# A change to a kernel

A Trainium2 kernel in raw Bass for eight cores. Each change is traced through the code before it is run; then its result is given, and at the end why.

## The inputs

From the reference program:

~~~python
kernel_name = 'mk_decoder_preln_d1_seqx_r8_63e151'
~~~

The reference program's inputs, by name, type and shape, before any split over the cores:

~~~text
x: float32 [4, 256, 256]
itok_BxS_13_99985: int32 [4, 256]
ctx_2048: float32 [4, 256, 256]
L0_attn_Wq: float32 [256, 512]
L0_attn_Wk: float32 [256, 128]
L0_attn_Wv: float32 [256, 128]
L0_attn_Wo: float32 [512, 256]
L0_attn_lambda_q1: float32 [16]
L0_attn_lambda_k1: float32 [16]
L0_attn_lambda_q2: float32 [16]
L0_attn_lambda_k2: float32 [16]
L0_attn_gn_w: float32 [512]
L0_attn_gn_b: float32 [512]
L0_ffn_router_w: float32 [8, 256]
L0_ffn_gate_w: float32 [8, 256, 176]
L0_ffn_up_w: float32 [8, 256, 176]
L0_ffn_down_w: float32 [8, 176, 256]
L0_ffn_s_gate_w: float32 [256, 352]
L0_ffn_s_gate_b: float32 [352]
L0_ffn_s_up_w: float32 [256, 352]
L0_ffn_s_up_b: float32 [352]
L0_ffn_s_down_w: float32 [352, 256]
L0_ffn_s_down_b: float32 [256]
~~~

## The kernel

This version passes the check below. Parts that the changes do not touch are left out, as marked.

~~~python
from contextlib import ExitStack
import numpy as np
import concourse.bass as bass
from concourse import mybir
F32 = mybir.dt.float32
F32R = mybir.dt.float32r
BF16 = mybir.dt.bfloat16
I32 = mybir.dt.int32
U32 = mybir.dt.uint32
ALU = mybir.AluOpType
ACT = mybir.ActivationFunctionType
AX_X = mybir.AxisListType.X
NCORES = 8
P = 128
NB, T, D = 4, 256, 256
NT, ND = T // P, D // P
H, KV, DH = 16, 4, 16
REP = H // KV
VW = 2 * DH
QC, KC = H * VW, KV * VW
NG = KV
NU = 2 * NG
LAMBDA_INIT = 0.2
EPS = 1e-5
E1, VOCAB = 4, 12500
E2, INNER = 8, 176
SI = 2 * INNER
HID = E2 * INNER + SI
NCH = (HID + P - 1) // P
LAST = HID - (NCH - 1) * P
MASKED = -1.0e30
C_ID, C_BLK, C_MASK = 0, P, 2 * P
C_COS, C_SIN = 3 * P, 3 * P + NT * DH
C_IOTA = C_SIN + NT * DH
C_OWN0, C_OWN1 = C_IOTA + E2, C_IOTA + E2 + 1
C_EPS, C_HALF, C_PLUS_HALF = C_OWN1 + 1, C_OWN1 + 2, C_OWN1 + 3
C_SIGN = C_PLUS_HALF + 1
NCONST = C_SIGN + 2
S_GNW, S_GNB, S_LAM, NSMALL = 0, NG, 2 * NG, 2 * NG + 4 * DH
QA = REP * VW
QB = QC - QA
HGROUPS = [(11, 3), (0, 4), (4, 4), (8, 3)]
NSPLIT = len(HGROUPS) - 1
def build(nc, a, out):
    ctx = ExitStack()
    with ctx:
        def sb(name, shape, dt=F32):
            return ctx.enter_context(nc.sbuf_tensor(name, shape, dt))
        def sem(name):
            return ctx.enter_context(nc.semaphore(name))
        wo = sb("wo", [P, NG, D + 1])
        ct = sb("ct", [P, ND, E1, D + 1])
        row_sum = sb("row_sum", [P, 1 + NG + ND * E1])
        sgu = sb("sgu", [P, ND, SI + E2 + SI])
        gu = sb("gu", [P, E2, ND, 2 * INNER])
        dn = sb("dn", [P, NCH, D])
        bias_in, bias = sb("bias_in", [3, 2, 2 * SI]), sb("bias", [1, D])
        const = sb("const", [P, NCONST])
        small = sb("small", [P, NSMALL])
        ident = const[:, C_ID:C_ID + P]
        ident_r = sb("ident_r", [P, P], F32R)
        ident_b = sb("ident_b", [P, P], BF16)
# ... lines 63 to 70 left out
        nmax = sb("nmax", [P, 2, NT, REP])
        sums, inv = sb("sums", [P, 2, NT, 2, REP]), sb("inv", [P, 2, NT, 2, REP])
        ratio = sb("ratio", [P, 2, NT, REP])
        ao = sb("ao", [P, NG, T])
        own_part = sb("own_part", [P, NG, NT, P])
        own = sb("own", [P, NG, P])
        y = sb("y", [P, NG, P])
        gstat, gmv = sb("gstat", [P, NG, 6]), sb("gmv", [P, NG, 2])
        gtmp = sb("gtmp", [P, 4, NG])
        x_own = sb("x_own", [P, D + 1])
        tok = sb("tok", [P, P], I32)
        reached, routed, half_routed = sb("reached", [P, E1 - 1, P]), sb("routed", [P, E1, P]), sb("half_routed", [P, E1, P])
        xb = sb("xb", [P, 2, D + 1])
        stat_b, mv_b, rstd_b = sb("stat_b", [P, 2, 6]), sb("mv_b", [P, 2, 2]), sb("rstd_b", [P, 2])
        half_b, half_sq = sb("half_b", [P, 2]), sb("half_sq", [P, 2])
        xc = sb("xc", [P, 2, D])
        xnt = sb("xnt", [P, 2, ND, P], F32R)
        std, std_parts, std_rows = sb("std", [P, 1]), sb("std_parts", [P, 3], F32R), sb("std_rows", [3, P], F32R)
        bias_rows = sb("bias_rows", [3, 2 * SI], F32R)
        rt = sb("rt", [P, 8, 8])
        top_i = sb("top_i", [P, 8], U32)
        comb = sb("comb", [P, E2])
        result = sb("result", [P, D])
        passed = sb("passed", [P, 64])
        with ExitStack() as attention:
            def sb_a(name, shape, dt=F32):
                return attention.enter_context(nc.sbuf_tensor(name, shape, dt))
            qt, kt = sb_a("qt", [P, H, T], F32R), sb_a("kt", [P, 2, KV, T], F32R)
            stack_q = sb_a("stack_q", [P, NT, H, 2, 4, DH], F32R)
            stack_k = sb_a("stack_k", [P, NT, KV, 2, 4, DH], F32R)
            x_in, xt, wqkv = sb_a("x_in", [P, NT, D]), sb_a("xt", [P, ND, T]), sb_a("wqkv", [P, ND, QC + 2 * KC])
            table = sb_a("table", [P, 2, NT, KC])
            rope, qk = sb_a("rope", [P, 2, NT, QC + KC]), sb_a("qk", [P, NT, QC + KC])
            probs = sb_a("probs", [P, 2, 2, REP * (T + P)])
            scale_t, diff_t = sb_a("scale_t", [P, NT, REP, P]), sb_a("diff_t", [P, 3, REP * P])
            v = sb_a("v", [P, NT, KC])
        n_whole = HGROUPS[NSPLIT][1]
        w_shape = ("gu", [P, E2, ND, 2 * INNER]), ("sgu", [P, ND, SI + E2 + SI]), ("dn", [P, NCH - n_whole, D])
        (gu_hi, sgu_hi, dn_hi), (gu_lo, sgu_lo, dn_lo) = (
            [sb(name + k, shape, F32R) for name, shape in w_shape] for k in ("_hi", "_lo"))
        gate_t, gate_a, hid = sb("gate_t", [P, HID]), sb("gate_a", [P, HID]), sb("hid", [P, HID])
        ht, ht_whole = sb("ht", [P, 2, NCH - n_whole, P], F32R), sb("ht_whole", [P, n_whole, P])
        xm = gate_t[:, 0:ND * E1 * P].rearrange("p (c e t) -> p c e t", c=ND, e=E1)
        hm = gate_a[:, 0:ND * E1 * P].rearrange("p (c e t) -> p c e t", c=ND, e=E1)
        z_tanh, z_sq, zh = (hid[:, k * D:(k + 1) * D] for k in range(3))
        bank = ctx.enter_context(nc.psum_tensor("bank", [P, 8, 512], F32))
        s_x, s_const, s_wk, s_wq, s_wv, s_small, s_own, s_tok = (
            sem("s_" + n) for n in ("x", "const", "wk", "wq", "wv", "small", "own", "tok"))
        s_wo, s_ctx, s_sgu, s_gu, s_dn, s_bias, s_out = (
            sem("s_" + n) for n in ("wo", "ctx", "sgu", "gu", "dn", "bias", "out"))
        f_ready, z_ready, c_ready = sem("f_ready"), sem("z_ready"), sem("c_ready")
        lam_sum, lam_exp, gn_ready = sem("lam_sum"), sem("lam_exp"), sem("gn_ready")
        a_aggr, a_var, a_rstd, a_xc, a_xt_mm, a_xt0, a_xt1 = (
            sem("a_" + n) for n in ("aggr", "var", "rstd", "xc", "xt_mm", "xt0", "xt1"))
        a_table, a_proj, a_v_mm, a_v, a_mul, a_rot, a_rot_b, a_hi, a_lo = (
            sem("a_" + n) for n in ("table", "proj", "v_mm", "v", "mul", "rot", "rot_b", "hi", "lo"))
        a_tk, a_kt0, a_kt1, a_tq, a_qt0, a_qt1 = (sem("a_" + n) for n in ("tk", "kt0", "kt1", "tq", "qt0", "qt1"))
        a_s, a_max, a_exp, a_inv, a_ratio, a_diff, a_scale = (
            [sem("a_%s%d" % (n, t)) for t in range(NT)] for n in ("s", "max", "exp", "inv", "ratio", "diff", "scale"))
        a_part, a_last, a_heads, a_tr, a_pv, a_ao = sem("a_part"), sem("a_last"), sem("a_heads"), sem("a_tr"), sem("a_pv"), sem("a_ao")
        a_ev, a_ev_late = [sem("a_ev%d" % k) for k in range(3)], sem("a_ev_late")
        t_reached, t_routed = sem("t_reached"), sem("t_routed")
        (g_part, g_read, g_half, g_own, g_agg, g_off, g_mean, g_dev, g_mm, g_eps, g_var, g_cen, g_y, g_y_last,
         g_wo) = (
            sem("g_" + n) for n in ("part", "read", "half", "own", "agg", "off", "mean", "dev", "mm", "eps", "var", "cen",
                                    "y", "y_last", "wo"))
        b_x, b_aggr, b_var, b_rstd, b_std, b_xc, b_tr, b_xm, b_xt, b_z, b_act, b_h, b_htr, b_hm, b_y = (
            sem("b_" + n) for n in ("x", "aggr", "var", "rstd", "std", "xc", "tr", "xm", "xt", "z", "act", "h", "htr", "hm",
                                    "y"))
        b_str, b_row, b_up, b_neg, b_re, b_tanh, b_hid, b_ctr, b_ct, b_down, b_out = (
            sem("b_" + n) for n in ("str", "row", "up", "neg", "re", "tanh", "hid", "ctr", "ct", "down", "out"))
        w_hi, w_lo_dve, w_lo_pool, b_xl, b_cl, b_route, b_shared, b_bias_hi, b_bias, w_mean = (
            sem(n) for n in ("w_hi", "w_lo_dve", "w_lo_pool", "b_xl", "b_cl", "b_route", "b_shared", "b_bias_hi", "b_bias", "w_mean"))
        dve_done, pool_done = sem("dve_done"), sem("pool_done")
        S_1, S_0 = (0, 2), 4
        T_BANK, LATE_BANK, O_BANK = (5, 6), (0, 2), 7
        XT_BANK, K_BANK, QA_BANK, QB_BANK, V_BANK, KT_BANK = (0, 1), 2, 3, (5, 6), 7, (1, 2)
        DEV_BANK, G_BANK, WO_BANK, WARM_BANK = (4, 6), (1, 3), 0, 2
        XM_BANK, Z_BANK, HM_BANK, Y_BANK, XN_BANK, STD_BANK = 4, (5, 6), (4, 7), 3, 5, 6
        SG_BANK, SU_BANK, EX_BANK, HT_BANK, DN_BANK = 5, 4, (6, 0, 1, 2, 4, 5, 6, 0), (3, 1, 2, 3), 7
        ROUTER, SHARED_UP = slice(0, E2), slice(E2, E2 + SI)
        def query_bank(g, t):
            return ((4, 3), T_BANK, T_BANK, (O_BANK, O_BANK))[g][t]
        def columns(n):
            return slice(E2 * INNER, HID) if n == 0 else slice((n - 1) * INNER, n * INNER)
        def width(t):
            return T if t == 1 else P
        def prob(u, t):
            c = slice(0, REP * T) if t == 1 else slice(REP * T, REP * (T + P))
            return probs[:, (u // 2) % 2, u % 2, c].rearrange("p (h s) -> p h s", h=REP)
        def score(u, t):
            o = bank[:, S_1[u % 2]:S_1[u % 2] + 2, :] if t == 1 else bank[:, S_0:S_0 + 1, :]
            return o.rearrange("p b (h s) -> p (b h) s", s=width(t))
        def parts(j, t):
            if j == 0:
                dst, src, places = stack_k[:, t, :, :, :, :], qk[:, t, QC:], (slice(0, 2), 2)
            else:
                hs, cols = (slice(0, REP), slice(0, QA)) if j == 1 else (slice(REP, H), slice(QA, QC))
                dst, src, places = stack_q[:, t, hs, :, :, :], qk[:, t, cols], (slice(0, 4, 2), 1)
            dst = dst.rearrange("p g l v d -> p (g l) v d")
            return src.rearrange("p (m d) -> p m d", d=DH), dst[:, :, places[0], :], dst[:, :, places[1], :]
        W_SHARED, W_EXPERT, W_DOWN = 0, ND, ND + E2
        def piece(i):
            if i < W_EXPERT:
                return sgu[:, i, :], sgu_hi[:, i, :], sgu_lo[:, i, :]
            if i < W_DOWN:
                e = i - W_EXPERT
                return gu[:, e, :, :], gu_hi[:, e, :, :], gu_lo[:, e, :, :]
            c0, n = HGROUPS[i - W_DOWN]
            o = slice(at(i - W_DOWN), at(i - W_DOWN) + n)
            return dn[:, c0:c0 + n, :], dn_hi[:, o, :], dn_lo[:, o, :]
        def at(j):
            return sum(n for _, n in HGROUPS[:j])
        DVE_PIECES = (2, 3, 8)
        def low_piece(engine, i):
            w, hi, lo = piece(i)
            return engine.tensor_tensor(lo, w, hi.bitcast(F32), ALU.subtract)
        BLOCKS = ((1, 0), (1, 1), (0, 0))
        HALVES = (slice(0, NG - 1), slice(NG - 1, NG))
        ORDER = (2, 0, 1)
        def transposed_bank(g, k):
            c = 3 * g + ORDER.index(k)
            return T_BANK[c % 2] if c < 3 * (NG - 1) else (S_0, *T_BANK)[ORDER.index(k)]
        PAIRS = (slice(0, REP // 2), slice(REP // 2, REP))
        def head_bank(g, k, h):
            if g == NG - 1 and k != ORDER[0] and h >= PAIRS[1].start:
                return LATE_BANK[ORDER.index(k) - 1]
            return transposed_bank(g, k)
        def evacuated(g, k):
            if g == NG - 2 and k == ORDER[1]:
                return a_ev_late, 1
            return a_ev[k], g + 1 - (g == NG - 1 and k == ORDER[1])
        def pair_evacuated(k, j):
            return a_ev[k], evacuated(NG - 1, k)[1] + j
        def pair_columns(j):
            return slice(PAIRS[j].start * P, PAIRS[j].stop * P)
        def pair_transposed(k, j):
            return 3 * (NG - 1) + 1 + 2 * j + ORDER.index(k)
        block = ctx.enter_context(nc.Block())
        @block.sync
        def _(sp):
            sp.dma_start(x_in[:, :, :], a["x"]).then_inc(s_x, 16)
            sp.dma_start(const[:, :], a["consts"]).then_inc(s_const, 16)
            sp.dma_start(wqkv[:, :, QC:QC + KC], a["wqkv"][:, :, QC:QC + KC]).then_inc(s_wk, 16)
            sp.dma_start(wqkv[:, :, 0:QC], a["wqkv"][:, :, 0:QC]).then_inc(s_wq, 16)
# ... lines 216 to 221 left out
            sp.dma_start(bias_in[:, :, :], a["bias_in"]).then_inc(s_bias, 16)
            sp.dma_start(bias[:, :], a["bias"]).then_inc(s_bias, 16)
            sp.dma_start(sgu[:, :, :], a["sgu"]).then_inc(s_sgu, 16)
            for e in range(0, E2, 2):
# ... lines 226 to 233 left out
        def _(pool):
# ... lines 235 to 240 left out
            pool.wait_ge(a_aggr, NT)
            pool.tensor_tensor(var_a[:, :], mv_a[:, :, 1], eps.to_broadcast([P, NT]), ALU.add).then_inc(a_var, 1)
            pool.wait_ge(a_var, 1)
            pool.tensor_tensor(rstd_a[:, :], var_a[:, :], minus_half.to_broadcast([P, NT]), ALU.pow
# ... lines 245 to 256 left out
            pool.tensor_scalar(gn[:, :, :], small[:, 0:2 * NG].rearrange("p (k g) -> p k g", k=2),
                               1.0 - LAMBDA_INIT, None, ALU.mult).then_inc(gn_ready, 1)
            pool.tensor_tensor(centre[:, :], ident, const[:, C_BLK:C_BLK + P], ALU.subtract).then_inc(gn_ready, 1)
            for t in range(NT):
                pool.wait_ge(a_mul, t + 1)
                pool.tensor_tensor(qk[:, t, QA:QC], rope[:, 0, t, QA:QC], rope[:, 1, t, QA:QC], ALU.add
                                   ).then_inc(a_rot_b, 1)
            def scale(g, t):
                pool.wait_ge(a_inv[t], g + 1)
                if g > 0:
                    pool.wait_ge(a_tr, 3 * g if t == 1 else 3 * g - 2)
                whole = slice(0, REP),
                for hs in (slice(h, h + 1) for h in range(REP)) if g == NG - 1 and t == 1 else whole:
                    n = hs.stop - hs.start
                    pool.tensor_tensor(scale_t[:, t, hs, :], ident.unsqueeze(1).to_broadcast([P, n, P]),
                                       inv[:, g % 2, t, 0, hs].unsqueeze(2).to_broadcast([P, n, P]), ALU.mult
                                       ).then_inc(a_scale[t], 1)
            def difference(g):
                first, second = prob(2 * g, 0), prob(2 * g + 1, 0)
                pool.wait_ge(a_ratio[0], g + 1)
                pool.tensor_tensor(second, second, ratio[:, g % 2, 0, :].unsqueeze(2).to_broadcast([P, REP, P]), ALU.mult
                                   ).then_inc(a_part, 1)
                pool.wait_ge(a_part, g + 1)
                pool.tensor_tensor(first, first, second, ALU.add).then_inc(a_diff[0], 1)
            def own_tokens(g):
                pool.wait_ge(a_ao, g + 1)
                for t, col in ((0, C_OWN0), (1, C_OWN1)):
                    pool.tensor_tensor(own_part[:, g, t, :], ao[:, g, t * P:(t + 1) * P],
                                       const[:, col:col + 1].to_broadcast([P, P]), ALU.mult).then_inc(g_part, 1)
                pool.wait_ge(g_part, 2 * g + 2)
                pool.tensor_tensor(own[:, g, :], own_part[:, g, 0, :], own_part[:, g, 1, :], ALU.add).then_inc(g_own, 1)
            scale(0, 0)
            difference(0)
            for g in range(NG):
                scale(g, 1)
                if g > 0:
                    own_tokens(g - 1)
                if g == NG - 2:
                    pool.wait_ge(t_reached, E1 + 1)
                    pool.tensor_tensor(routed[:, 1:E1 - 1, :], reached[:, 0:E1 - 2, :], reached[:, 1:, :], ALU.subtract
                                       ).then_inc(t_routed, 1)
                    pool.wait_ge(t_routed, 1)
                    pool.tensor_tensor(half_routed[:, :, :].rearrange("p e t -> p (e t)"), routed[:, :, :].rearrange("p e t -> p (e t)"),
                                       const[:, C_PLUS_HALF:C_PLUS_HALF + 1].to_broadcast([P, E1 * P]), ALU.mult
                                       ).then_inc(t_routed, 1)
                if g + 1 < NG:
                    scale(g + 1, 0)
                if g + 2 < NG:
                    difference(g + 1)
            def low(i):
                pool.wait_ge(w_hi, i + 1)
                low_piece(pool, i).then_inc(w_lo_pool, 1)
            low(0)
            for k, gs in enumerate(HALVES):
                pool.wait_ge(g_eps, k + 1)
                pool.tensor_tensor(gtmp[:, 3, gs], gtmp[:, 2, gs], minus_half.to_broadcast([P, gs.stop - gs.start]),
                                   ALU.pow).then_inc(g_var, 1)
            low(1)
            for k in range(2):
                pool.wait_ge(b_aggr, k + 1)
                pool.tensor_tensor(var_b[:, k:k + 1], mv_b[:, k, 1:2], eps, ALU.add).then_inc(b_var, 1)
                pool.wait_ge(b_var, k + 1)
                pool.tensor_tensor(rstd_b[:, k:k + 1], var_b[:, k:k + 1], minus_half, ALU.pow).then_inc(b_rstd, 1)
                pool.wait_ge(b_rstd, k + 1)
                if k == 1:
                    pool.tensor_tensor(std[:, :], var_b[:, k:k + 1], rstd_b[:, k:k + 1], ALU.mult).then_inc(b_std, 1)
                    pool.wait_ge(b_std, 1)
                    pool.tensor_tensor(std_parts[:, 0:2], std[:, :].to_broadcast([P, 2]), const[:, C_SIGN:C_SIGN + 2],
                                       ALU.mult).then_inc(b_std, 1)
                    pool.wait_ge(b_std, 2)
                    pool.tensor_tensor(std_parts[:, 2:3], std[:, :], std_parts[:, 0:1].bitcast(F32), ALU.subtract
                                       ).then_inc(b_std, 1)
                pool.tensor_scalar(half_b[:, k:k + 1], rstd_b[:, k:k + 1], 0.5, None, ALU.mult).then_inc(pool_done, 1)
                pool.wait_ge(pool_done, 2 * k + 1)
                pool.tensor_tensor(half_sq[:, k:k + 1], half_b[:, k:k + 1], rstd_b[:, k:k + 1], ALU.mult
                                   ).then_inc(pool_done, 1)
                if k == 0:
                    pool.wait_ge(b_bias_hi, 1)
                    pool.tensor_tensor(bias_rows[:, :], bias_rows[:, :].bitcast(F32), bias_in[:, 1, :], ALU.subtract
                                       ).then_inc(b_bias, 1)
                for i in ((4, 5, 6), (7, 9, *range(W_DOWN, W_DOWN + NSPLIT)))[k]:
                    low(i)
        @block.scalar
        def _(act):
            act.preload_act_table(ACT.Exp)
            act.wait_ge(a_xt_mm, 1)
            act.activation(xt[:, :, 0:P], bank[:, XT_BANK[0], 0:D].rearrange("p (c t) -> p c t", c=ND), ACT.Copy
                           ).then_inc(a_xt0, 1)
            act.wait_ge(lam_sum, 1)
            act.activation(lam[:, 2:4], lam[:, 0:2], ACT.Exp).then_inc(lam_exp, 1)
            def high(j):
                act.wait_ge(a_rot if j < 2 else a_rot_b, j % 2 + 1)
                for t in range(NT) if j < 2 else (j - 2,):
                    src, hi, lo = parts(min(j, 2), t)
                    n = src.shape[1]
                    ins = act.activation(hi, src.unsqueeze(2).to_broadcast([P, n, 2, DH]), ACT.Copy)
                ins.then_inc(a_hi, 1)
            def keys(t):
                act.wait_ge(a_tk, t + 1)
                act.wait_ge(z_ready, 3)
                for l in range(t, 2):
                    r = slice(64 * l, 64 * l + 64)
                    ins = act.activation(kt[r, l, :, t * P:(t + 1) * P],
                                         bank[r, KT_BANK[t], :].rearrange("p (g s) -> p g s", g=KV), ACT.Copy)
                ins.then_inc(a_kt0, 1)
            def queries(g):
                act.wait_ge(a_tq, NT * g + 1)
                act.activation(qt[:, REP * g:REP * (g + 1), 0:P],
                               bank[:, query_bank(g, 0), :].rearrange("p (h s) -> p h s", h=REP), ACT.Copy,
                               scale=DH ** -0.5).then_inc(a_qt0, 1)
            def values():
                act.wait_ge(a_v_mm, 1)
                act.wait_ge(a_rstd, 1)
                for t in range(NT):
                    ins = act.activation(v[:, t, :], bank[:, V_BANK, t * KC:(t + 1) * KC], ACT.Copy,
                                         scale=rstd_a[:, t:t + 1])
                ins.then_inc(a_v, 1)
            def exps(u, t):
                g, l = u // 2, u % 2
                act.wait_ge(a_max[t], u + 1)
                if g >= 2:
                    act.wait_ge(a_tr, 3 * (g - 2) + 3)
                for h in range(REP):
                    ins = act.activation(prob(u, t)[:, h, :], score(u, t)[:, h, :], ACT.Exp,
                                         bias=nmax[:, u % 2, t, h:h + 1], accum_out=sums[:, g % 2, t, l, h:h + 1])
                ins.then_inc(a_exp[t], 1)
            def evacuate(g, k):
                act.wait_ge(a_tr, 3 * g + ORDER.index(k) + 1)
                act.activation(diff_t[:, k, :], bank[:, transposed_bank(g, k), :], ACT.Copy).then_inc(a_ev[k], 1)
            def take_pair(j):
                cols = pair_columns(j)
                act.wait_ge(a_tr, pair_transposed(ORDER[1], j))
                act.activation(diff_t[:, ORDER[1], cols], bank[:, head_bank(NG - 1, ORDER[1], PAIRS[j].start), cols],
                               ACT.Copy).then_inc(a_ev[ORDER[1]], 1)
            def outputs(g):
                act.wait_ge(a_pv, g + 1)
                act.activation(ao[:, g, :], bank[:, O_BANK, 0:T], ACT.Copy).then_inc(a_ao, 1)
            def high_piece(i):
                w, hi, _ = piece(i)
                act.activation(hi, w, ACT.Copy).then_inc(w_hi, 1)
# ... lines 397 to 421 left out
            act.wait_ge(s_sgu, 16)
            act.wait_ge(s_gu, 16 * (E2 // 2))
            act.wait_ge(s_dn, 32)
            evacuate(NG - 1, 2)
# ... lines 426 to 429 left out
            act.wait_ge(g_read, 1)
            act.activation(own_part[:, NG - 1, 0, :], bank[:, O_BANK, 0:P], ACT.Copy, scale=const[:, C_OWN0:C_OWN0 + 1]
                           ).then_inc(g_half, 1)
            for g in range(NG - 1):
                act.wait_ge(g_var, 1)
                act.wait_ge(g_cen, g + 1)
                act.activation(y[:, g, :], own[:, g, :], ACT.Identity, scale=gtmp[:, 3, g:g + 1],
                               bias=gn[:, 1, g:g + 1]).then_inc(g_y, 1)
            def residual(k, b):
                act.wait_ge(b_xc, k + 1)
                act.activation(xb[:, k, :], bank[:, b, 0:D + 1], ACT.Copy).then_inc(b_x, 1)
            high_piece(2)
            act.wait_ge(s_bias, 32)
            act.activation(bias_rows[:, :], bias_in[:, 0, :], ACT.Copy).then_inc(b_bias_hi, 1)
            residual(0, WO_BANK)
            for i in range(3, 7):
                high_piece(i)
            act.wait_ge(pool_done, 2)
            for h in range(ND):
                act.wait_ge(b_z, h + 1)
                cols = slice(h * P, (h + 1) * P)
                act.activation(z_tanh[:, cols], bank[:, Z_BANK[h], 0:P], ACT.Tanh, scale=half_b[:, 0:1])
                act.activation(z_sq[:, cols], bank[:, Z_BANK[h], 0:P], ACT.Square, scale=rstd_b[:, 0:1]
                               ).then_inc(b_act, 1)
                for i in ((7,), range(8, W_DOWN + NSPLIT))[h]:
                    high_piece(i)
            act.wait_ge(b_tr, 2)
            act.activation(xnt[:, 0, :, :], bank[:, XN_BANK, 0:D].rearrange("p (c t) -> p c t", c=ND), ACT.Copy
                           ).then_inc(b_xt, 1)
            residual(1, Y_BANK)
            act.wait_ge(b_str, 1)
            act.activation(std_rows[:, :], bank[0:3, STD_BANK, 0:P], ACT.Copy).then_inc(b_row, 1)
            act.wait_ge(b_neg, 1)
            act.activation(rt[:, 1, :], bank[:, SU_BANK, ROUTER], ACT.Exp, bias=rt[:, 0, 5:6],
                           scale=rstd_b[:, 1:2], accum_out=rt[:, 0, 1:2]).then_inc(b_re, 1)
            def gate(n):
                src = bank[:, SG_BANK, 0:SI] if n == 0 else bank[:, EX_BANK[n - 1], 0:INNER]
                act.wait_ge(b_up, n + 1)
                act.activation(gate_t[:, columns(n)], src, ACT.Tanh, scale=half_b[:, 1:2]).then_inc(b_tanh, 1)
            def hidden_t(j):
                c0, n = HGROUPS[j]
                act.wait_ge(b_ctr, j + 1)
                src = bank[:, HT_BANK[j], 0:n * P].rearrange("p (c t) -> p c t", c=n)
                if j == NSPLIT:
                    act.activation(ht_whole[:, :, :], src, ACT.Copy).then_inc(b_ct, 1)
                    return
                o = ht[:, 0, at(j):at(j) + n, :]
                if c0 + n == NCH:
                    act.activation(o[:, 0:n - 1, :], src[:, 0:n - 1, :], ACT.Copy)
                    act.activation(o[0:LAST, n - 1, :], src[0:LAST, n - 1, :], ACT.Copy).then_inc(b_ct, 1)
                else:
                    act.activation(o, src, ACT.Copy).then_inc(b_ct, 1)
            act.wait_ge(pool_done, 4)
            for n in range(5):
                gate(n)
# ... lines 485 to 493 left out
        def _(dve):
            steps, turn = [0], [0]
            def mark(ins):
                ins.then_inc(dve_done, 1)
                steps[0] += 1
            def settle():
                dve.wait_ge(dve_done, steps[0])
            def apart():
                k = turn[0] = (turn[0] + 1) % 64
                dve.tensor_copy(passed[:, k:k + 1], one_col)
# ... lines 504 to 514 left out
            for t in range(NT):
                dve.wait_ge(a_aggr, t + 1)
                dve.tensor_scalar(x_in[:, t, :], x_in[:, t, :], mv_a[:, t, 0:1], None, ALU.subtract).then_inc(a_xc, 1)
            dve.wait_ge(s_const, 16)
            dve.tensor_copy(ident_r[:, :], ident)
# ... lines 520 to 529 left out
            settle()
            dve.tensor_reduce(lam[:, 0:2], lams[:, 0:4:2, :], AX_X, ALU.add).then_inc(lam_sum, 1)
            def rotate(j, which=range(2)):
                dve.wait_ge(a_proj, j + 1)
# ... lines 534 to 557 left out
            def low(j):
                dve.wait_ge(a_hi, j + 1)
                for t in range(NT) if j < 2 else (j - 2,):
                    src, hi, lo = parts(min(j, 2), t)
                    ins = dve.tensor_tensor(lo, src, hi[:, :, 0, :].bitcast(F32), ALU.subtract)
                ins.then_inc(a_lo, 1)
            def keys():
                dve.wait_ge(a_tk, 2)
                dve.wait_ge(z_ready, 3)
                dve.tensor_copy(kt[0:64, 0, :, P:], bank[0:64, KT_BANK[1], :].rearrange("p (g s) -> p g s", g=KV)
                                ).then_inc(a_kt1, 1)
            def queries(g):
                dve.wait_ge(a_tq, NT * g + 2)
                dve.tensor_scalar(qt[:, REP * g:REP * (g + 1), P:],
                                  bank[:, query_bank(g, 1), :].rearrange("p (h s) -> p h s", h=REP), DH ** -0.5, None,
                                  ALU.mult).then_inc(a_qt1, 1)
            def maxima(u, t):
                dve.wait_ge(a_s[t], u + 1)
                dve.tensor_reduce(nmax[:, u % 2, t, :], score(u, t), AX_X, ALU.max, negate=True).then_inc(a_max[t], 1)
            def ratios(g, t):
                gb = g % 2
                dve.wait_ge(a_exp[t], 2 * g + 2)
                dve.reciprocal(inv[:, gb, t, :, :], sums[:, gb, t, :, :]).then_inc(a_inv[t], 1)
                dve.wait_ge(a_inv[t], g + 1)
                dve.scalar_tensor_tensor(ratio[:, gb, t, :], inv[:, gb, t, 1, :], lam[:, 5:6], sums[:, gb, t, 0, :],
                                         ALU.mult, ALU.mult).then_inc(a_ratio[t], 1)
            def difference(g, t):
                dve.wait_ge(a_ratio[t], g + 1)
                apart()
                for h in range(REP):
                    p = prob(2 * g, t)[:, h, :]
                    ins = dve.scalar_tensor_tensor(p, prob(2 * g + 1, t)[:, h, :], ratio[:, g % 2, t, h:h + 1], p,
                                                   ALU.mult, ALU.add)
                    if g == NG - 1 and t == 1:
                        ins.then_inc(a_heads, 1)
                if g < NG - 1 or t == 0:
                    ins.then_inc(a_diff[1] if t == 1 else a_last, 1)
            def evacuate(g, k):
                dve.wait_ge(a_tr, 3 * g + ORDER.index(k) + 1)
                dve.tensor_copy(diff_t[:, k, :], bank[:, transposed_bank(g, k), :]).then_inc(evacuated(g, k)[0], 1)
            def take_pair(j):
                cols = pair_columns(j)
                dve.wait_ge(a_tr, pair_transposed(ORDER[2], j))
                dve.tensor_copy(diff_t[:, ORDER[2], cols], bank[:, head_bank(NG - 1, ORDER[2], PAIRS[j].start), cols]
                                ).then_inc(a_ev[ORDER[2]], 1)
            def group_stats(g):
                if g < NG - 1:
                    dve.wait_ge(a_ao, g + 1)
                    mark(dve.bn_stats(gstat[:, g, :], ao[:, g, :]))
                else:
                    dve.wait_ge(a_pv, NG)
                    dve.bn_stats(gstat[:, g, :], bank[:, O_BANK, 0:T]).then_inc(g_read, 1)
            def group_aggr(g):
                if g < NG - 1:
                    settle()
                else:
                    dve.wait_ge(g_read, 1)
                dve.bn_aggr(gmv[:, g, :], gstat[:, g, :]).then_inc(g_agg, 1)
            def group_means(k, gs):
                dve.wait_ge(g_off, k + 1)
                mark(dve.tensor_copy(gtmp[:, 1, gs], bank[:, DEV_BANK[k], gs]))
                copied = steps[0]
                dve.wait_ge(g_mean, k + 1)
                mark(dve.tensor_copy(gtmp[:, 0, gs], bank[:, G_BANK[k], 0:2 * NG].rearrange("p (g s) -> p g s", s=2)[:, gs, 0]))
                dve.wait_ge(dve_done, copied)
                dve.tensor_tensor(gtmp[:, 1, gs], gtmp[:, 1, gs], gtmp[:, 1, gs], ALU.mult).then_inc(g_dev, 1)
            def group_vars(k, gs):
                dve.wait_ge(g_mm, k + 1)
                dve.tensor_scalar(gtmp[:, 2, gs], bank[:, G_BANK[k], 0:2 * NG].rearrange("p (g s) -> p g s", s=2)[:, gs, 1],
                                  EPS, None, ALU.add).then_inc(g_eps, 1)
            def centred(g):
                dve.tensor_scalar(own[:, g, :], own[:, g, :], gtmp[:, 0, g:g + 1], gn[:, 0, g:g + 1], ALU.subtract,
                                  ALU.mult).then_inc(g_cen, 1)
            row_mats = x_own[:, :].unsqueeze(1), wo, ct[:, :, :, :].rearrange("p c e d -> p (c e) d")
            row_at = 0, 1, 1 + NG
            def reach(e, o):
                dve.wait_ge(s_tok, 16)
                dve.tensor_scalar(o, tok[:, :], float(e * (VOCAB // E1)), None, ALU.is_ge).then_inc(t_reached, 1)
            def row_sums(m, loaded, first, n):
                dve.wait_ge(loaded, 16)
                c = row_at[m] + first
                mark(dve.tensor_reduce(row_sum[:, c:c + n], row_mats[m][:, first:first + n, 0:D], AX_X, ALU.add))
            def row_means(m, first, n):
                settle()
                c = row_at[m] + first
                dve.tensor_scalar(row_mats[m][:, first:first + n, D], row_sum[:, c:c + n], 1.0 / D, None, ALU.mult
                                  ).then_inc(w_mean, 1)
# ... lines 645 to 671 left out
            for g in range(NG):
# ... lines 673 to 685 left out
                if g == 1:
                    reach(E1 - 1, routed[:, E1 - 1, :])
                    dve.tensor_scalar(routed[:, 0, :], tok[:, :], float(VOCAB // E1), None, ALU.is_lt).then_inc(t_reached, 1)
                if g == NG - 1:
                    group_stats(g - 2)
# ... lines 691 to 722 left out
            group_vars(1, HALVES[1])
            settle()
            centred(NG - 1)
            row_sums(2, s_ctx, 2, 2)
            dve.wait_ge(g_cen, NG)
            dve.wait_ge(g_var, 2)
            dve.tensor_scalar(y[:, NG - 1, :], own[:, NG - 1, :], gtmp[:, 3, NG - 1:], gn[:, 1, NG - 1:], ALU.mult, ALU.add
                              ).then_inc(g_y_last, 1)
            row_sums(2, s_ctx, E1, 2)
            def norm(k):
                src = bank[:, (WO_BANK, Y_BANK)[k], :]
                dve.tensor_scalar(xc[:, k, :], src[:, 0:D], src[:, D:D + 1], None, ALU.subtract).then_inc(b_xc, 1)
                dve.wait_ge(b_xc, k + 1)
                mark(dve.bn_stats(stat_b[:, k, :], xc[:, k, :]))
            def variance(k):
                dve.bn_aggr(mv_b[:, k, :], stat_b[:, k, :]).then_inc(b_aggr, 1)
            def masked(dst, src, mask, done):
                for es in (slice(0, E1 // 2), slice(E1 // 2, E1)):
                    dve.tensor_tensor(dst[:, es, :], src.unsqueeze(1).to_broadcast([P, E1 // 2, P]), mask[:, es, :],
                                      ALU.mult).then_inc(done, 1)
            dve.wait_ge(g_wo, 1)
            norm(0)
            dve.wait_ge(b_tr, 1)
            dve.wait_ge(t_routed, 1)
            settle()
            for c in range(ND):
                masked(xm[:, c, :, :], bank[:, XM_BANK, c * P:(c + 1) * P], routed, b_xm)
                if c == 0:
                    variance(0)
            def low_weights(i):
                dve.wait_ge(w_hi, i + 1)
                low_piece(dve, i).then_inc(w_lo_dve, 1)
            low_weights(2)
            row_means(2, 0, E1)
            row_sums(2, s_ctx, 6, 1)
            for h in range(ND):
                cols = slice(h * P, (h + 1) * P)
                dve.wait_ge(b_act, h + 1)
                dve.scalar_tensor_tensor(zh[:, cols], z_tanh[:, cols], 1.0, z_sq[:, cols], ALU.add, ALU.mult
                                         ).then_inc(b_h, 1)
                if h == 0:
                    row_sums(2, s_ctx, 7, 1)
                dve.wait_ge(b_htr, h + 1)
                dve.wait_ge(t_routed, 2)
                masked(hm[:, h, :, :], bank[:, HM_BANK[h], 0:P], half_routed, b_hm)
                if h == 0:
                    row_means(2, E1, E1)
            low_weights(3)
            low_weights(8)
            dve.wait_ge(b_y, 1)
            norm(1)
            settle()
            apart()
            variance(1)
            dve.wait_ge(b_xt, 1)
            dve.tensor_tensor(xnt[:, 1, :, :], bank[:, XN_BANK, 0:D].rearrange("p (c t) -> p c t", c=ND),
                              xnt[:, 0, :, :].bitcast(F32), ALU.subtract).then_inc(b_xl, 1)
            done = []
            def gated(n):
                src = bank[:, SG_BANK, 0:SI] if n == 0 else bank[:, EX_BANK[n - 1], 0:INNER]
                dve.wait_ge(b_tanh, n + 1)
                mark(dve.scalar_tensor_tensor(gate_a[:, columns(n)], gate_t[:, columns(n)], 1.0, src, ALU.add, ALU.mult))
                done.append(steps[0])
            def hidden(n):
                up = bank[:, SU_BANK, SHARED_UP] if n == 0 else bank[:, EX_BANK[n - 1], INNER:2 * INNER]
                dve.wait_ge(dve_done, done[n])
                if n == 0:
                    dve.wait_ge(b_shared, 1)
                dve.scalar_tensor_tensor(hid[:, columns(n)], gate_a[:, columns(n)],
                                         half_sq[:, 1:2] if n == 0 else comb[:, n - 1:n], up, ALU.mult, ALU.mult
                                         ).then_inc(b_hid, 1)
            def low_hidden(j):
                c0, n = HGROUPS[j]
                dve.wait_ge(b_ct, j + 1)
                whole = n - (c0 + n == NCH)
                src = bank[:, HT_BANK[j], 0:n * P].rearrange("p (c t) -> p c t", c=n)
                hi, lo = (ht[:, k, at(j):at(j) + n, :] for k in range(2))
                ins = dve.tensor_tensor(lo[:, 0:whole, :], src[:, 0:whole, :], hi[:, 0:whole, :].bitcast(F32),
                                        ALU.subtract)
                if whole < n:
                    ins = dve.tensor_tensor(lo[0:LAST, whole, :], src[0:LAST, whole, :],
                                            hi[0:LAST, whole, :].bitcast(F32), ALU.subtract)
                ins.then_inc(b_cl, 1)
            dve.wait_ge(b_route, 1)
            dve.wait_ge(b_rstd, 2)
            mark(dve.tensor_reduce(rt[:, 0, 0:1], bank[:, SU_BANK, ROUTER], AX_X, ALU.max, negate=True))
            settle()
            dve.tensor_tensor(rt[:, 0, 5:6], rt[:, 0, 0:1], rstd_b[:, 1:2], ALU.mult).then_inc(b_neg, 1)
            dve.wait_ge(b_re, 1)
            mark(dve.reciprocal(rt[:, 0, 2:3], rt[:, 0, 1:2]))
            settle()
            apart()
            mark(dve.tensor_scalar(rt[:, 2, :], rt[:, 1, :], rt[:, 0, 2:3], None, ALU.mult))
            settle()
            apart()
            mark(dve.max(rt[:, 3, :], rt[:, 2, :]))
            settle()
            apart()
            mark(dve.max_index(top_i[:, :], rt[:, 3, :], rt[:, 2, :]))
            mark(dve.tensor_tensor(rt[:, 0, 3:4], rt[:, 3, 0:1], rt[:, 3, 1:2], ALU.add))
            settle()
            mark(dve.reciprocal(rt[:, 0, 4:5], rt[:, 0, 3:4]))
            mark(dve.tensor_copy(rt[:, 4, :], top_i[:, :]))
            gated(0)
            settle()
            dve.wait_ge(pool_done, 4)
            mark(dve.tensor_scalar(rt[:, 5, 0:2], rt[:, 3, 0:2], rt[:, 0, 4:5], half_sq[:, 1:2], ALU.mult, ALU.mult))
            hidden(0)
            settle()
            iota = const[:, C_IOTA:C_IOTA + E2]
            mark(dve.tensor_scalar(rt[:, 6, :], iota, rt[:, 4, 0:1], rt[:, 5, 0:1], ALU.is_equal, ALU.mult))
            mark(dve.tensor_scalar(rt[:, 7, :], iota, rt[:, 4, 1:2], rt[:, 5, 1:2], ALU.is_equal, ALU.mult))
            settle()
            mark(dve.tensor_tensor(comb[:, :], rt[:, 6, :], rt[:, 7, :], ALU.add))
            gated(1)
            for n in range(1, E2 + 1):
                if n < E2:
                    gated(n + 1)
                hidden(n)
                if n in (3, 6, 8):
                    low_hidden((3, 6, 8).index(n))
            dve.wait_ge(b_x, 2)
            dve.wait_ge(b_down, 1)
            dve.tensor_tensor(result[:, :], bank[:, DN_BANK, 0:D], xb[:, 1, 0:D], ALU.add).then_inc(b_out, 1)
        @block.tensor
        def _(pe):
            def warm(b, n):
                for _ in range(n):
                    pe.matmul(bank[:, b, :], filler[:, 0:P], filler[:, :], start=True, stop=True)
            def transposed(o, src, n):
                for c in range(n):
                    last = pe.transpose(o[:, c * P:(c + 1) * P], src[:, c * P:(c + 1) * P], ident)
                return last
# ... lines 856 to 858 left out
            for t in range(NT):
                pe.wait_ge(a_xc, t + 1)
                transposed(bank[:, XT_BANK[t], :], x_in[:, t, :], ND).then_inc(a_xt_mm, 1)
            def projection(t, o, cols, cs=range(ND)):
                pe.wait_ge((a_xt0, a_xt1)[t], 1)
                for c in cs:
                    last = pe.matmul(o, xt[:, c, t * P:(t + 1) * P], wqkv[:, c, cols], start=c == 0, stop=c == ND - 1)
                return last
            def keys(t):
                pe.wait_ge(z_ready, 3)
                pe.wait_ge(a_lo, 1)
                for g in range(KV):
                    last = pe.matmul(bank[:, KT_BANK[t], g * P:(g + 1) * P],
                                     stack_k[:, t, g, :, :, :].rearrange("p l v d -> p (l v d)"), ident_r[:, :],
                                     start=True, stop=True)
                last.then_inc(a_tk, 1)
            def queries(g, t):
# ... lines 876 to 938 left out
            def group_mean(k, gs):
                pe.wait_ge(g_agg, gs.stop)
                n = slice(2 * gs.start, 2 * gs.stop)
                pe.matmul(bank[:, DEV_BANK[k], gs], centre[:, :], gmv[:, gs, 0], start=True, stop=True,
                          skip_group_check=True).then_inc(g_off, 1)
                pe.matmul(bank[:, G_BANK[k], n], blk, gmv[:, gs, :].rearrange("p g s -> p (g s)"), start=True,
                          stop=False, skip_group_check=True).then_inc(g_mean, 1)
            def group_var(k, gs):
                pe.wait_ge(g_dev, k + 1)
                pe.matmul(bank[:, G_BANK[k], 2 * gs.start + 1:2 * gs.stop:2], blk, gtmp[:, 1, gs], start=False, stop=True,
                          skip_group_check=True).then_inc(g_mm, 1)
            pe.wait_ge(s_wk, 16)
            for t in range(NT):
# ... lines 952 to 1028 left out
            for g in range(NG):
                pe.wait_ge(*(g_y, g + 1) if g < NG - 1 else (g_y_last, 1))
                last = pe.matmul(bank[:, WO_BANK, 0:D + 1], y[:, g, :], wo[:, g, :], start=False, stop=g == NG - 1,
                                 skip_group_check=True)
            last.then_inc(g_wo, 1)
            def gates(h, cs, es=range(E1)):
                cols = slice(h * P, (h + 1) * P)
                for c in cs:
                    for e in es:
                        pe.wait_ge(b_xm, 2 * c + 1 + e // (E1 // 2))
                        last = pe.matmul(bank[:, Z_BANK[h], 0:P], xm[:, c, e, :], ct[:, c, e, cols],
                                         start=c == 0 and e == 0, stop=c == ND - 1 and e == E1 - 1)
                if c == ND - 1 and e == E1 - 1:
                    last.then_inc(b_z, 1)
            def downs(c, es):
                pe.wait_ge(w_mean, 3 + c)
                for e in es:
                    pe.wait_ge(b_hm, 2 * c + 1 + e // (E1 // 2))
                    last = pe.matmul(bank[:, Y_BANK, 0:D + 1], hm[:, c, e, :], ct[:, c, e, :], start=False,
                                     stop=c == ND - 1 and e == E1 - 1, skip_group_check=True)
                return last
            def gated_t(h):
                pe.wait_ge(b_h, h + 1)
                pe.transpose(bank[:, HM_BANK[h], 0:P], zh[:, h * P:(h + 1) * P], ident).then_inc(b_htr, 1)
            warm(WARM_BANK, 3)
            pe.wait_ge(b_xc, 1)
# ... lines 1055 to 1061 left out
            gates(1, (ND - 1,), range(E1 // 2, E1))
            pe.wait_ge(b_x, 1)
            pe.matmul(bank[:, Y_BANK, 0:D + 1], ident, xb[:, 0, :], start=True, stop=False, skip_group_check=True)
            downs(0, range(0, 2))
# ... lines 1066 to 1074 left out
            def low_part(i):
                if i in DVE_PIECES:
                    pe.wait_ge(w_lo_dve, DVE_PIECES.index(i) + 1)
                else:
                    pe.wait_ge(w_lo_pool, i + 1 - sum(k < i for k in DVE_PIECES))
            def high_rows(o, lhs, rhs, start):
                pe.matmul(o, lhs, rhs[0], start=start, stop=False, skip_group_check=True)
                pe.matmul(o, lhs, rhs[1], start=False, stop=False, skip_group_check=True)
            def split(o, lhs, rhs, start, stop):
                high_rows(o, lhs[0], rhs, start)
                return pe.matmul(o, lhs[1], rhs[0], start=False, stop=stop, skip_group_check=True)
            def deviations():
                pe.wait_ge(b_std, 3)
                pe.transpose(bank[0:3, STD_BANK, 0:P], std_parts[:, :].bitcast(F32), ident).then_inc(b_str, 1)
            def shared_bias(o, k):
                return pe.matmul(o, std_rows[:, :], bias_rows[:, k * SI:(k + 1) * SI], start=False,
                                 stop=True, skip_group_check=True)
            def shared_product(o, cols):
                for c in range(ND):
                    low_part(W_SHARED + c)
# ... lines 1095 to 1102 left out
            pe.wait_ge(b_xt, 1)
            shared_product(bank[:, SU_BANK, 0:E2 + SI], slice(SI, SI + E2 + SI)).then_inc(b_route, 1)
            shared_product(bank[:, SG_BANK, 0:SI], slice(0, SI))
            pe.wait_ge(b_bias, 1)
            pe.wait_ge(b_row, 1)
            shared_bias(bank[:, SG_BANK, 0:SI], 0).then_inc(b_up, 1)
            def expert(n):
                low_part(W_EXPERT + n - 1)
                if n > 4:
                    pe.wait_ge(b_hid, 1 if n < 7 else n - 5)
                for c in range(ND):
                    last = split(bank[:, EX_BANK[n - 1], 0:2 * INNER], [xnt[:, k, c, :] for k in range(2)],
                                 (gu_hi[:, n - 1, c, :], gu_lo[:, n - 1, c, :]), c == 0, c == ND - 1)
                last.then_inc(b_up, 1)
            def hidden_t(j, ready):
                c0, n = HGROUPS[j]
                pe.wait_ge(b_hid, ready)
                if j == NSPLIT:
                    pe.wait_ge(b_cl, 1)
                for c in range(c0, c0 + n):
                    r = P if c < NCH - 1 else LAST
                    last = pe.transpose(bank[0:r, HT_BANK[j], (c - c0) * P:(c - c0 + 1) * P], hid[:, c * P:c * P + r],
                                        ident)
                last.then_inc(b_ctr, 1)
# ... lines 1127 to 1143 left out
            expert(1)
            pe.wait_ge(b_re, 1)
            shared_bias(bank[:, SU_BANK, SHARED_UP], 1).then_inc(b_shared, 1)
            expert(2)
            expert(3)
# ... lines 1149 to 1179 left out
def by_partition(w):
    return np.ascontiguousarray(w.reshape(w.shape[0] // P, P, w.shape[1]).transpose(1, 0, 2))
def kernel(**inputs):
# ... lines 1183 to 1188 left out
    bias, none = np.concatenate([i["s_gate_b"], i["s_up_b"]]), np.zeros(2 * SI, np.float32)
# ... lines 1190 to 1202 left out
    for core in range(NCORES):
# ... lines 1204 to 1208 left out
    aps = {name: nc.dram_tensor("dram_" + name, arr.shape, mybir.dt.from_np(arr.dtype), kind="ExternalInput").ap()
           for name, arr in in_maps[0].items()}
    out = nc.dram_tensor("out", (P, D), F32, kind="ExternalOutput").ap()
# ... lines 1212 to 1216 left out
~~~

## The check

Each version is built for the chip and then run in the instruction-level simulator with its race detector on. The run must end, and the outputs must be finite and agree with the reference within bounds. A version can fail by a data race, a semaphore race, a deadlock, NaN or inf, wrong values, a read of memory that it has not written, or a refusal by the build. The simulator fills memory that was never written with NaN and refuses most reads of bytes that still belong to an earlier tile.

## Change 1, to the kernel above

~~~diff
--- before.py
+++ after.py
@@ -83,11 +83,12 @@
         xb = sb("xb", [P, 2, D + 1])
         stat_b, mv_b, rstd_b = sb("stat_b", [P, 2, 6]), sb("mv_b", [P, 2, 2]), sb("rstd_b", [P, 2])
         half_b, half_sq = sb("half_b", [P, 2]), sb("half_sq", [P, 2])
+        quarter_sq = sb("quarter_sq", [P, 1])
         xc = sb("xc", [P, 2, D])
         xnt = sb("xnt", [P, 2, ND, P], F32R)
         std, std_parts, std_rows = sb("std", [P, 1]), sb("std_parts", [P, 3], F32R), sb("std_rows", [3, P], F32R)
         bias_rows = sb("bias_rows", [3, 2 * SI], F32R)
-        rt = sb("rt", [P, 8, 8])
+        top, second = sb("top", [P, E2]), sb("second", [P, E2])
         top_i = sb("top_i", [P, 8], U32)
         comb = sb("comb", [P, E2])
         result = sb("result", [P, D])
@@ -112,7 +113,7 @@
         ht, ht_whole = sb("ht", [P, 2, NCH - n_whole, P], F32R), sb("ht_whole", [P, n_whole, P])
         xm = gate_t[:, 0:ND * E1 * P].rearrange("p (c e t) -> p c e t", c=ND, e=E1)
         hm = gate_a[:, 0:ND * E1 * P].rearrange("p (c e t) -> p c e t", c=ND, e=E1)
-        z_tanh, z_sq, zh = (hid[:, k * D:(k + 1) * D] for k in range(3))
+        z_tanh, zh = (hid[:, k * D:(k + 1) * D] for k in range(2))
         bank = ctx.enter_context(nc.psum_tensor("bank", [P, 8, 512], F32))
         s_x, s_const, s_wk, s_wq, s_wv, s_small, s_own, s_tok = (
             sem("s_" + n) for n in ("x", "const", "wk", "wq", "wv", "small", "own", "tok"))
@@ -148,6 +149,8 @@
         DEV_BANK, G_BANK, WO_BANK, WARM_BANK = (4, 6), (1, 3), 0, 2
         XM_BANK, Z_BANK, HM_BANK, Y_BANK, XN_BANK, STD_BANK = 4, (5, 6), (4, 7), 3, 5, 6
         SG_BANK, SU_BANK, EX_BANK, HT_BANK, DN_BANK = 5, 4, (6, 0, 1, 2, 4, 5, 6, 0), (3, 1, 2, 3), 7
+        RT_BANK = 3
+        top_e, gap, share, weight, first = (bank[:, RT_BANK, 384 + 8 * k:384 + 8 * (k + 1)] for k in range(5))
         ROUTER, SHARED_UP = slice(0, E2), slice(E2, E2 + SI)
         def query_bank(g, t):
             return ((4, 3), T_BANK, T_BANK, (O_BANK, O_BANK))[g][t]
@@ -311,6 +314,7 @@
                 pool.wait_ge(g_eps, k + 1)
                 pool.tensor_tensor(gtmp[:, 3, gs], gtmp[:, 2, gs], minus_half.to_broadcast([P, gs.stop - gs.start]),
                                    ALU.pow).then_inc(g_var, 1)
+            pool.wait_ge(g_y_last, 1)
             low(1)
             for k in range(2):
                 pool.wait_ge(b_aggr, k + 1)
@@ -330,6 +334,9 @@
                 pool.wait_ge(pool_done, 2 * k + 1)
                 pool.tensor_tensor(half_sq[:, k:k + 1], half_b[:, k:k + 1], rstd_b[:, k:k + 1], ALU.mult
                                    ).then_inc(pool_done, 1)
+                if k == 1:
+                    pool.wait_ge(pool_done, 2 * k + 2)
+                    pool.tensor_scalar(quarter_sq[:, :], half_sq[:, 1:2], 0.5, None, ALU.mult).then_inc(pool_done, 1)
                 if k == 0:
                     pool.wait_ge(b_bias_hi, 1)
                     pool.tensor_tensor(bias_rows[:, :], bias_rows[:, :].bitcast(F32), bias_in[:, 1, :], ALU.subtract
@@ -449,7 +456,7 @@
                 act.wait_ge(b_z, h + 1)
                 cols = slice(h * P, (h + 1) * P)
                 act.activation(z_tanh[:, cols], bank[:, Z_BANK[h], 0:P], ACT.Tanh, scale=half_b[:, 0:1])
-                act.activation(z_sq[:, cols], bank[:, Z_BANK[h], 0:P], ACT.Square, scale=rstd_b[:, 0:1]
+                act.activation(bank[:, Z_BANK[h], 0:P], bank[:, Z_BANK[h], 0:P], ACT.Square, scale=rstd_b[:, 0:1]
                                ).then_inc(b_act, 1)
                 for i in ((7,), range(8, W_DOWN + NSPLIT))[h]:
                     high_piece(i)
@@ -460,8 +467,8 @@
             act.wait_ge(b_str, 1)
             act.activation(std_rows[:, :], bank[0:3, STD_BANK, 0:P], ACT.Copy).then_inc(b_row, 1)
             act.wait_ge(b_neg, 1)
-            act.activation(rt[:, 1, :], bank[:, SU_BANK, ROUTER], ACT.Exp, bias=rt[:, 0, 5:6],
-                           scale=rstd_b[:, 1:2], accum_out=rt[:, 0, 1:2]).then_inc(b_re, 1)
+            act.wait_ge(pool_done, 3)
+            act.activation(share[:, 0:2], gap[:, 0:2], ACT.Tanh, scale=half_b[:, 1:2]).then_inc(b_re, 1)
             def gate(n):
                 src = bank[:, SG_BANK, 0:SI] if n == 0 else bank[:, EX_BANK[n - 1], 0:INNER]
                 act.wait_ge(b_up, n + 1)
@@ -758,7 +765,7 @@
             for h in range(ND):
                 cols = slice(h * P, (h + 1) * P)
                 dve.wait_ge(b_act, h + 1)
-                dve.scalar_tensor_tensor(zh[:, cols], z_tanh[:, cols], 1.0, z_sq[:, cols], ALU.add, ALU.mult
+                dve.scalar_tensor_tensor(zh[:, cols], z_tanh[:, cols], 1.0, bank[:, Z_BANK[h], 0:P], ALU.add, ALU.mult
                                          ).then_inc(b_h, 1)
                 if h == 0:
                     row_sums(2, s_ctx, 7, 1)
@@ -804,36 +811,28 @@
                                             hi[0:LAST, whole, :].bitcast(F32), ALU.subtract)
                 ins.then_inc(b_cl, 1)
             dve.wait_ge(b_route, 1)
-            dve.wait_ge(b_rstd, 2)
-            mark(dve.tensor_reduce(rt[:, 0, 0:1], bank[:, SU_BANK, ROUTER], AX_X, ALU.max, negate=True))
-            settle()
-            dve.tensor_tensor(rt[:, 0, 5:6], rt[:, 0, 0:1], rstd_b[:, 1:2], ALU.mult).then_inc(b_neg, 1)
-            dve.wait_ge(b_re, 1)
-            mark(dve.reciprocal(rt[:, 0, 2:3], rt[:, 0, 1:2]))
+            dve.wait_ge(b_x, 2)
+            mark(dve.max(top[:, :], bank[:, SU_BANK, ROUTER]))
             settle()
             apart()
-            mark(dve.tensor_scalar(rt[:, 2, :], rt[:, 1, :], rt[:, 0, 2:3], None, ALU.mult))
+            mark(dve.max_index(top_i[:, :], top[:, :], bank[:, SU_BANK, ROUTER]))
+            mark(dve.tensor_scalar(gap[:, 0:1], top[:, 0:1], top[:, 1:2], None, ALU.subtract))
+            settle()
+            mark(dve.tensor_copy(top_e, top_i[:, :]))
+            dve.tensor_scalar(gap[:, 1:2], top[:, 1:2], top[:, 0:1], None, ALU.subtract).then_inc(b_neg, 1)
+            dve.wait_ge(b_re, 1)
+            dve.wait_ge(pool_done, 5)
+            mark(dve.tensor_scalar(weight[:, 0:2], share[:, 0:2], 1.0, quarter_sq[:, :], ALU.add, ALU.mult))
             settle()
             apart()
-            mark(dve.max(rt[:, 3, :], rt[:, 2, :]))
+            iota = const[:, C_IOTA:C_IOTA + E2]
+            mark(dve.tensor_scalar(first, iota, top_e[:, 0:1], weight[:, 0:1], ALU.is_equal, ALU.mult))
+            mark(dve.tensor_scalar(second[:, :], iota, top_e[:, 1:2], weight[:, 1:2], ALU.is_equal, ALU.mult))
             settle()
-            apart()
-            mark(dve.max_index(top_i[:, :], rt[:, 3, :], rt[:, 2, :]))
-            mark(dve.tensor_tensor(rt[:, 0, 3:4], rt[:, 3, 0:1], rt[:, 3, 1:2], ALU.add))
-            settle()
-            mark(dve.reciprocal(rt[:, 0, 4:5], rt[:, 0, 3:4]))
-            mark(dve.tensor_copy(rt[:, 4, :], top_i[:, :]))
+            mark(dve.tensor_tensor(comb[:, :], first, second[:, :], ALU.add))
             gated(0)
-            settle()
             dve.wait_ge(pool_done, 4)
-            mark(dve.tensor_scalar(rt[:, 5, 0:2], rt[:, 3, 0:2], rt[:, 0, 4:5], half_sq[:, 1:2], ALU.mult, ALU.mult))
             hidden(0)
-            settle()
-            iota = const[:, C_IOTA:C_IOTA + E2]
-            mark(dve.tensor_scalar(rt[:, 6, :], iota, rt[:, 4, 0:1], rt[:, 5, 0:1], ALU.is_equal, ALU.mult))
-            mark(dve.tensor_scalar(rt[:, 7, :], iota, rt[:, 4, 1:2], rt[:, 5, 1:2], ALU.is_equal, ALU.mult))
-            settle()
-            mark(dve.tensor_tensor(comb[:, :], rt[:, 6, :], rt[:, 7, :], ALU.add))
             gated(1)
             for n in range(1, E2 + 1):
                 if n < E2:
~~~

### Trace

1. Hunks in order.
- SBUF: adds `quarter_sq` [P,1], `top` and `second` [P,8]; drops `rt` [P,8,8].
- `z_tanh, zh` become `hid` columns 0:256 and 256:512; `z_sq` goes.
- `RT_BANK = 3`; `top_e, gap, share, weight, first` are 8-wide slices of bank 3, columns 384 to 424.
- Pool: a wait on `g_y_last` before `low(1)`; a fifth `pool_done` increment from `quarter_sq`.
- ACT: Square writes in place into `Z_BANK[h]` (5, 6); Exp of the router becomes Tanh of `gap` into `share`, after `pool_done` 3.
- DVE: `zh` reads the PSUM square; the routing chain is rewritten, with `b_x` 2 in place of `b_rstd` 2 and `comb` formed before `gated(0)`.

2. Names. Is anything used before it exists, or shadowed? `bank` is entered before the new slices are taken. Pool's `difference` assigns its own `first, second`, local to that function. `row_sums` and `row_means` take `first` as a parameter. The printed DVE body assigns neither name at its own level, and no `rt` or `z_sq` remains in it. Some DVE lines are left out, so a rebinding there is not visible. SBUF falls from 256 to 68 bytes per partition for these tensors.

3. In-place Square. For h=0, Tanh reads bank 5 and then Square reads and overwrites it; both are ACT instructions. Each element of Square is written from its own read. Output is fp32, legal for ScalarE into PSUM. DVE then waits `b_act` h+1 and reads `z_tanh` from SBUF and one PSUM tensor, within the one-PSUM-input limit.

4. Does another engine enter bank 5 or 6 during the longer life of the square? For h=0 DVE reads bank 5 while ACT may run h=1 on bank 6, and `gates(1)` writes bank 6 only. The next use of bank 5 is `XN_BANK`, transposes of `xc[:,1,:]`, which `norm(1)` writes after both `zh` instructions and after `b_y`. PE reaches `b_y` only through `gated_t`, which waits `b_h` 1 and 2, and the `b_hm` waits. Bank 6 as `STD_BANK` comes after `b_std` 3, which hangs on `variance(1)`. Both reuses follow the reads.

5. The moved `zh`. Columns 256:512 do not meet `z_tanh` 0:256. The later writer is `hidden(n)`: n=2 writes 176:352, n=3 352:528. PE must have finished reading `zh`: those transposes raise `b_htr`, on which DVE waits before `masked(hm...)`, long before `hidden`. That closes it.

6. Pool wait on `g_y_last`. Can it form a cycle? DVE raises it after `g_cen` NG and `g_var` 2. Pool gives both `g_var` increments in the loop just above the new wait. ACT produces `g_cen`'s consumers but not `g_y_last`. PE uses `w_lo_pool` only in the later products. A level wait shared by PE and Pool consumes nothing. No cycle in the printed lines.

7. `pool_done`. k=0 gives 1 and 2; k=1 gives 3 (`half_b`), 4 (`half_sq`), 5 (`quarter_sq`). Pool waits `2*k+2` = 4 before reading `half_sq[:,1:2]`. Only Pool increments. ACT's 2, 3 and 4 and DVE's 4 and 5 therefore name the intended products. `quarter_sq` sits before Pool's `low(7)`, so it waits on nothing new.

8. Bank 3 before the first routing write. `downs` ends with `b_y`; `norm(1)` reads on DVE itself; ACT's `residual(1, Y_BANK)` reads columns 0:257 and increments `b_x` to 2. DVE now has `dve.wait_ge(b_x, 2)` before `gap[:, 0:1]` is written, so ACT has left the bank. On ACT, `residual(1)` stands before its `b_str` and `b_neg` waits, and needs `b_xc` 2 only, already given. No deadlock.

9. Bank 3 between DVE and ACT. `max` → settle → apart → `max_index` and `gap[:,0:1]` → settle → `top_e` copy, then `gap[:,1:2]` raising `b_neg`. DVE is FIFO, so the `top_e` write precedes the `gap[1]` completion. ACT enters bank 3 only after `b_neg`. DVE's next instruction touching bank 3 is `weight`, after `b_re` 1, which ACT's `share` write raises. The two engines alternate, no overlap.

10. Bank 3 and PE. `HT_BANK[0]` = 3, with three chunks in columns 0:384, so no bytes meet, but sharing the bank matters. The group (11,3) covers columns 1408 to 1760 of `hid`, that is `columns(0)`, written by `hidden(0)`; `hidden_t` waits `b_hid` with a `ready` argument that is in left-out lines, and any `ready` of at least 1 suffices. `hidden(0)` now stands after `comb`, the last reader of `first`; `hidden(0)` also waits `dve_done` to `done[0]`, above `comb`'s step. `EX_BANK` holds 6, 0, 1, 2, 4, 5, never 3; `DN_BANK` is 7. PE enters bank 3 only after the DVE chain is finished.

11. Bank 4. `max` and `max_index` read `SU_BANK`, while PE's `shared_bias` writes it after `b_re`. `max_index` is marked and settled before `gap[:,1:2]`, hence before `b_neg` and `b_re`. `b_shared` then gates `hidden(0)`. `expert(5)` uses bank 4 after `b_hid` 1. Ordered.

12. Operand legality. `top_e` is a uint32 to fp32 copy into PSUM, 4 bytes. `weight` takes one PSUM input and SBUF scalar `quarter_sq`. `first` and `second` take `iota` from SBUF with two fp32 PSUM pointer scalars; the PSUM page says pointer scalars do not count toward the one-PSUM-input limit, and `norm` already passes `src[:, D:D+1]` from PSUM. `comb` adds one PSUM and one SBUF tensor. `max_index` has a single PSUM input.

13. First reads. `gap` 0:2, `share` 0:2, `weight` 0:2, `top_e` 0:8, `first` 0:8 and `second` 0:8 are each written in exactly the range read. Between `weight` and `first` stand settle and apart; settle and later waits guard `comb`: `hidden(1)` waits `done[1]`, past `comb`.

14. Arithmetic. Old weight is p1/(p1+p2)·half_sq, with p proportional to exp(rstd·l). That ratio is sigmoid(rstd·(l1−l2)) = 0.5(1+tanh(0.5·rstd·gap)). The scale is `half_b` = 0.5·rstd and the factor is `quarter_sq` = 0.5·half_sq. Entry 1 uses the opposite gap. Positive rstd keeps raw logits in softmax order. The values agree up to rounding.

15. Removed `b_rstd` 2 wait: DVE now reads no `rstd_b` there; `half_b` and `half_sq` come under `pool_done`. The removed settles around `rt` have no remaining operand.

16. Weighing. No fault was followed to a failure. The riskiest new access is the routing scratch in bank 3, shared with ACT's residual and PE's `hidden_t(0)`; `dve.wait_ge(b_x, 2)` closes one end and `hidden(0)` after `comb` the other. What remains open is only the left-out lines. The forecast is a pass.

Verdict before the run: it passes the check (chance of passing: 84 in 100).

### Result

The version passed the check. It also gave the right result on a Trainium2 chip.

## Why change 1 passed

A near version failed with a data race:

~~~text
PsumBankConflict: PSUM bank conflict (core 0): Activation READ(bank) and the earlier DVE WRITE(bank) both use PSUM bank 3, partitions 0-31, and nothing orders them: the earlier instruction is DVE instruction #168 and engine Activation is only synchronized with DVE instructions through #167.
Prior Instruction I-730 : DVE TensorCopy wait:S[dve_done]>=31 out=[dt.float32@bank_set+1920:[[4096, 128], [1, 8]]] in=[dt.uint32@top_i_set:[[8, 128], [1, 8]]]  update:S[dve_done]++1
[cut]
~~~

From that version to this one:

~~~diff
--- before.py
+++ after.py
@@ -818,7 +818,7 @@
             mark(dve.max_index(top_i[:, :], top[:, :], bank[:, SU_BANK, ROUTER]))
             mark(dve.tensor_scalar(gap[:, 0:1], top[:, 0:1], top[:, 1:2], None, ALU.subtract))
-            dve.tensor_scalar(gap[:, 1:2], top[:, 1:2], top[:, 0:1], None, ALU.subtract).then_inc(b_neg, 1)
             settle()
             mark(dve.tensor_copy(top_e, top_i[:, :]))
+            dve.tensor_scalar(gap[:, 1:2], top[:, 1:2], top[:, 0:1], None, ALU.subtract).then_inc(b_neg, 1)
             dve.wait_ge(b_re, 1)
             dve.wait_ge(pool_done, 5)
~~~

The easiest place to break was PSUM bank 3, where `top_e`, `gap` and `share` lie side by side and two engines take turns. The rule, which the PSUM page states and the message applies, is that two engines may not be in one bank and quadrant unordered, whatever the columns.

ACT enters the bank for `share[:, 0:2], gap[:, 0:2]` after `b_neg`. That increment rides on the `gap[:, 1:2]` subtract, which now stands behind `mark(dve.tensor_copy(top_e, top_i[:, :]))`. Waiting for the subtract therefore covers the copy in front of it.

In the near version the subtract stood before `settle()` and the copy. The message names that copy as DVE instruction #168 and says ACT is synchronized only through #167, which fits the subtract standing just ahead of it. ACT's read of `gap` then had nothing ordering it against the write of `top_e`, though their columns differ.

On the way back, DVE's `weight` waits `b_re` 1, raised by the `share` write. Before the chain, `dve.wait_ge(b_x, 2)` puts the first `gap` write after ACT's `residual(1, Y_BANK)`.

The trace in hindsight. The forecast was right, and step 9 decided it: the `top_e` copy precedes the `gap[:,1:2]` completion that raises `b_neg`, the very order the near version lacked. Step 16 ranked the `b_x` end and the `hidden(0)` end above it.

Step 6 is false in "ACT produces `g_cen`'s consumers but not `g_y_last`" as a description of the chain: DVE's `y[:, NG - 1, :]` is a consumer of `g_cen` too; the no-cycle finding stands. Step 13 is false in "exactly the range read" for `top_e`: the copy writes 0:8 and only columns 0 and 1 are read. Every column read is still written first, so its finding holds.

Step 10's `ready` argument and step 2's check for rebinding rested on left-out lines; the pass settles both for the simulator, and the chip result was right too. The counts recheck: `pool_done` reaches 5, and the tanh form equals the two-way softmax share.

To carry over. When scratch moves into a PSUM bank that two engines share, check that the increment releasing the other engine rides on the last instruction that touches the bank, even one writing columns the other engine does not read, or on a later compute instruction of the same engine.
